# A change to a kernel

A Trainium2 kernel in raw Bass. Each change is traced through the code before it is run; then its result is given, and at the end why.

## The inputs

The reference program's inputs, by name, type and shape:

~~~text
x: float32 [8, 512, 256]
cond_1024: float32 [8, 256]
L0_cond_router_w: float32 [8, 256]
L0_cond_router_t_w: float32 [8, 256]
L0_cond_router_bias: float32 [8]
L0_cond_sw1: float32 [512, 256]
L0_cond_sw3: float32 [512, 256]
L0_cond_sw2: float32 [256, 512]
L0_cond_rw1: float32 [8, 128, 256]
L0_cond_rw2: float32 [8, 256, 128]
L1_cond_W1: float32 [256, 256]
L1_cond_b1: float32 [256]
L1_cond_W2: float32 [256, 256]
L1_cond_b2: float32 [256]
L2_cond_base_up: float32 [256, 256]
L2_cond_base_down: float32 [256, 256]
L2_cond_ln_gamma: float32 [256]
L2_cond_ln_beta: float32 [256]
L2_cond_W1: float32 [256, 256]
L2_cond_bias1: float32 [256]
L2_cond_W2: float32 [256, 8192]
L2_cond_bias2: float32 [8192]
L3_cond_Wxz: float32 [256, 256]
L3_cond_bxz: float32 [256]
L3_cond_Whz: float32 [256, 256]
L3_cond_bhz: float32 [256]
L3_cond_Wxr: float32 [256, 256]
L3_cond_bxr: float32 [256]
L3_cond_Whr: float32 [256, 256]
L3_cond_bhr: float32 [256]
L3_cond_Wxh: float32 [256, 256]
L3_cond_bxh: float32 [256]
L3_cond_Whh: float32 [256, 256]
L3_cond_bhh: float32 [256]
L3_cond_Whq: float32 [256, 256]
L3_cond_bhq: float32 [256]
~~~

## The kernel

This version passes the check below. Parts that the changes do not touch are left out, as marked.

~~~python
from contextlib import ExitStack
import numpy as np
import concourse.bass as bass
from concourse import mybir
ALU = mybir.AluOpType
ACT = mybir.ActivationFunctionType
F32 = mybir.dt.float32
BF16 = mybir.dt.bfloat16
U32 = mybir.dt.uint32
AX_X = mybir.AxisListType.X
P = 128
B, T, D = 8, 512, 256
KC = D // P
TOK = P
STEPS = TOK // B
BLOCKS = T // STEPS
HS = 512
EXPERTS, HR = 8, 128
RANK = 8
BR = B * RANK
ADAPT = 4 * RANK * D
PARTS = 3
GATE_OPS = 13
Z, R, H = range(3)
EPS_GATE, EPS_LN = 1e-9, 1e-5
def count(m, per, extra=0):
    return m[0] * (2 * per) + ((m[1] + 1) * per + extra)
def pair_count(m, per):
    return m[0] * per + (m[1] // 2 + 1) * per
def step_count(m, s):
    return m[0] * (2 * STEPS) + (m[1] * STEPS + s + 1)
def token_start(m):
    return m[0] * (2 * TOK) + m[1] * TOK
def build(nc, a, out):
    with ExitStack() as ctx:
        def sb(name, shape, dt=F32):
            return ctx.enter_context(nc.sbuf_tensor(name, shape, dt))
        def ps(name, shape=(P, 512), dt=F32):
            return ctx.enter_context(nc.psum_tensor(name, list(shape), dt))
        def sem(name):
            return ctx.enter_context(nc.semaphore(name))
# ... lines 42 to 55 left out
        aw2 = sb("aw2", [P, KC, ADAPT])
        lnab = sb("lnab", [P, 3, KC])
        abias = sb("abias", [BR, 4, D])
        wx = sb("wx", [P, 3, KC, D])
        wh = sb("wh", [P, 3, KC, D])
        wrest = sb("wrest", [P, 3, KC, D])
        whp = sb("whp", [P, PARTS, 3, KC, D], BF16)
        wq = sb("wq", [P, KC, D])
        wqh = sb("wqh", [P, KC, D])
        bx = sb("bx", [P, 3, KC])
        bh = sb("bh", [P, 3, KC])
        bxh = sb("bxh", [P, 3, KC])
        bq = sb("bq", [P, KC])
        ident = sb("ident", [P, P])
        identb = sb("identb", [P, P], BF16)
# ... lines 71 to 73 left out
        condT = cond_tok[:, :, 0:B]
# ... lines 75 to 114 left out
        um = sb("um", [BR, TOK])
        vm = sb("vm", [BR, TOK])
        x3 = sb("x3", [P, 2, KC, TOK])
        xp = aw2[:, 0, 0:2 * PARTS * 3 * KC * TOK].rearrange("p (u a g k t) -> p u a g k t", u=2, a=PARTS, g=3, k=KC)
        hist = aw2[:, 1, 0:2 * PARTS * KC * TOK].rearrange("p (u a k t) -> p u a k t", u=2, a=PARTS, k=KC)
        rh = sb("rh", [P, PARTS, KC, B])
        rg = sb("rg", [P, KC, B])
        zg = sb("zg", [P, KC, B])
        zsum = sb("zsum", [P, KC, B])
        zh = sb("zh", [P, KC, B])
        ht = sb("ht", [P, KC, B])
        fresh = sb("fresh", [P, KC, B])
        osb = sb("osb", [P, KC, TOK])
        xpv = xp.bitcast(BF16)
        histv = hist.bitcast(BF16)
        rhv = rh[:].bitcast(BF16)
        def xp_part(par, part, g, s):
            return xpv[:, par, part, g, :, 2 * s * B + 1:2 * (s + 1) * B:2]
        def xp_all(par, g, s):
            return xpv[:, par, :, g, :, 2 * s * B + 1:2 * (s + 1) * B:2].rearrange("p a k c -> p k a c")
        def hist_part(par, part, k, s):
            return histv[:, par, part, k, 2 * s * B + 1:2 * (s + 1) * B:2]
        def hist_all(par, k, s):
            return histv[:, par, :, k, 2 * s * B + 1:2 * (s + 1) * B:2]
        def before(par, s):
            return (par, s - 1) if s else (1 - par, STEPS - 1)
        p_r, p_z, p_h = ps("p_r"), ps("p_z"), ps("p_h")
        bank = [ps(f"bank{i}") for i in range(5)]
        A1, A3, E47, D4, E5 = bank
        pr = p_r[:, 0:KC * B].rearrange("p (k c) -> p k c", k=KC)
        ph = p_h[:, 0:KC * B].rearrange("p (k c) -> p k c", k=KC)
        pz = p_z[:, 0:KC * PARTS * B].rearrange("p (k a c) -> p k a c", k=KC, a=PARTS)
        y_ps = D4[:, 0:KC * TOK].rearrange("p (k t) -> p k t", k=KC)
        score_ps = D4[:, 0:EXPERTS]
        l0_ps = E5[:, 0:KC * TOK].rearrange("p (k t) -> p k t", k=KC)
        mid_ps = E5[:, 0:KC * TOK].rearrange("p (k t) -> p k t", k=KC)
        low_ps = E5[0:BR, KC * TOK:(KC + 1) * TOK]
        proj_ps = E5[:, :].rearrange("p (g k t) -> p g k t", g=2, k=KC)
        cond_in, l1_in, ad_in, ad2_in, l0_in, l0r_in, l2_in, rec_in, const_in, wx_in = (
            sem(n) for n in ("cond_in", "l1_in", "ad_in", "ad2_in", "l0_in", "l0r_in", "l2_in", "rec_in",
                             "const_in", "wx_in"))
        abias_in, bias_in, wq_in, setup_pool = (sem(n) for n in ("abias_in", "bias_in", "wq_in", "setup_pool"))
        x_in = [sem("x_in0"), sem("x_in1")]
        stored = sem("stored")
        low_in = sem("low_in")
        split_w, setup_pe, setup_act, setup_dve, wrow_dve, adapt_pe, lowT_pe, ready_dve = (
            sem(n) for n in ("split_w", "setup_pe", "setup_act", "setup_dve", "wrow_dve", "adapt_pe", "lowT_pe",
                             "ready_dve"))
# ... lines 163 to 171 left out
         score_in, gating, sa_done, gs_done, pe47_done, ge47_done, pe03_done, ge03_done,
         x1_done, x2_done, um_done, g2_done, vm_done, x3_done, rz_mid, rz_low, h_mid_x,
         h_low_x, out_done) = (sem(n) for n in names)
        (r_done, z_done, h_done, rg_done, zg_done, ht_done, rh_hi, rh_mid, rh_low, zsum_done, zh_done,
         fresh_done, st_hi, st_mid, st_low) = (
            sem(n) for n in ("r_done", "z_done", "h_done", "rg_done", "zg_done", "ht_done", "rh_hi",
                             "rh_mid", "rh_low", "zsum_done", "zh_done", "fresh_done", "st_hi", "st_mid", "st_low"))
        block = ctx.enter_context(nc.Block())
        def blocks(eng, body):
            body((0, 0), 0, False, True, True)
            with eng.Fori(0, (BLOCKS - 4) // 2) as j:
                body((j, 1), 1, True, True, True)
                body((j, 2), 0, True, True, True)
            body((0, BLOCKS - 3), 1, True, True, True)
            body((0, BLOCKS - 2), 0, True, True, False)
            body((0, BLOCKS - 1), 1, True, False, False)
        def later(m, d):
            return (m[0], m[1] + d)
# ... lines 190 to 215 left out
        def _(pool):
# ... lines 217 to 228 left out
            pool.dma_start(bh[:], a["bh"]).then_inc(bias_in, 16)
            pool.dma_start(bq[:], a["bq"]).then_inc(bias_in, 16)
            for b in range(B):
                pool.dma_start(abias[b * RANK:(b + 1) * RANK], a["abias"]).then_inc(abias_in, 16)
            pool.wait_ge(setup_dve, 3)
            pool.tensor_tensor(lnv[:, 2:3], lnv[:, 0:1], lnv[:, 1:2], ALU.pow).then_inc(setup_pool, 1)
            pool.wait_ge(rec_in, 48)
            for g, scale in ((Z, 0.5), (R, 0.5), (H, 0.25)):
                pool.tensor_scalar(wrest[:, g], wh[:, g], scale, None, ALU.mult).then_inc(split_w, 1)
            pool.wait_ge(split_w, 3)
            pool.tensor_copy(whp[:, 0], wrest[:]).then_inc(split_w, 1)
            pool.wait_ge(split_w, 4)
            pool.tensor_tensor(wh[:], wrest[:], whp[:, 0], ALU.subtract).then_inc(split_w, 1)
            pool.wait_ge(split_w, 5)
            pool.tensor_copy(whp[:, 1], wh[:]).then_inc(split_w, 1)
            pool.wait_ge(split_w, 6)
            pool.tensor_tensor(wrest[:], wh[:], whp[:, 1], ALU.subtract).then_inc(split_w, 1)
            pool.wait_ge(split_w, 7)
            pool.tensor_copy(whp[:, 2], wrest[:]).then_inc(split_w, 1)
            pool.wait_ge(wq_in, 16)
            pool.tensor_scalar(wqh[:], wq[:], 0.5, None, ALU.mult).then_inc(split_w, 1)
            def exp_scores(m):
                pool.wait_ge(score_in, count(m, 1))
                pool.tensor_tensor(expn[:], euler[:], score[:], ALU.pow).then_inc(score_exp, 1)
            pool.memset(euler[:], float(np.e)).then_inc(setup_pool, 1)
            pool.wait_ge(setup_pool, 2)
            exp_scores((0, 0))
            def xcols(m):
                at = token_start(m)
                return at if type(at) is int else pool.snap(at)
            def load_x(at, par):
                pool.dma_start(xt[:, par], a["xT"][:, :, bass.ds(at, TOK)]).then_inc(x_in[par], 16)
            def store(m):
                at = xcols(m)
                pool.wait_ge(out_done, count(m, 1))
                pool.dma_start(out[:, :, bass.ds(at, TOK)], osb[:]).then_inc(stored, 16)
# ... lines 265 to 267 left out
            def body(m, par, has_y, has_l23, has_l0):
                if has_l0 and not (type(m[0]) is int and m[1] + 3 >= BLOCKS):
                    x_block = xcols(later(m, 3))
                    pool.wait_ge(x1_done, count(later(m, 1), 1))
                    load_x(x_block, 1 - par)
                if has_y:
                    store(later(m, -1))
                if has_l0:
                    exp_scores(later(m, 2))
# ... lines 277 to 280 left out
        def _(pe):
            def mm(o, w, x, start, stop):
                return pe.matmul(o, w, x, start=start, stop=stop, skip_group_check=True)
            def scores(m, par):
                pe.wait_ge(x_in[par], pair_count(m, 16))
                for k in range(KC):
                    i = mm(score_ps, xt[:, par, k], rw[:, k], k == 0, k == KC - 1)
                i.then_inc(scores_done, 1)
# ... lines 289 to 302 left out
            def l0_out(half, kind, chunks, start=False, done=None):
                for c in chunks:
                    w = sw2 if kind == "s" else rw2
                    g = gs[:, c * TOK:(c + 1) * TOK] if kind == "s" else ge[:, c // 4, c % 4 * TOK:(c % 4 + 1) * TOK]
                    i = mm(l0_ps[:, half], w[:, c, half * P:(half + 1) * P], g, start and c == chunks[0], False)
                if done is not None:
                    i.then_inc(done, 1)
# ... lines 310 to 336 left out
            def project(par, slot, g, half, done=None):
                for k in range(KC):
                    i = mm(proj_ps[:, slot, half], wx[:, g, k, half * P:(half + 1) * P], x3[:, par, k],
                           k == 0, k == KC - 1)
                if done is not None:
                    i.then_inc(done, 1)
            def y_out(m, par, waited):
                pe.wait_ge(st_hi, step_count(m, STEPS - 1) + 1)
                for half in range(KC):
                    for k in range(KC):
                        i = mm(y_ps[:, half], wqh[:, k, half * P:(half + 1) * P], hist[:, par, 0, k], k == 0, k == KC - 1)
                i.then_inc(y_done, 1)
            def inject(p_, par, g, s):
                for part in range(PARTS):
                    mm(p_, identb[:], xp_part(par, part, g, s), part == 0, False)
            def recur(p_, g, parts, done):
                for part, (ready, at, view) in enumerate(parts):
                    pe.wait_ge(ready, at)
                    for wpart in range(PARTS - part):
                        for half in range(KC):
                            for k in range(KC):
                                i = mm(p_[:, half], whp[:, wpart, g, k, half * P:(half + 1) * P], view(k), False,
                                       part == PARTS - 1)
                i.then_inc(done, 1)
            def step(m, par, s, first_in_block):
                n = step_count(m, s)
                bp, bs = before(par, s)
                if first_in_block:
                    pe.wait_ge(h_low_x, count(m, 1))
                    pe.wait_ge(rz_low, count(m, 1))
                    inject(pr, par, R, s)
                recur(pr, R, [(q, n, lambda k, part=part: hist_part(bp, part, k, bs))
                              for part, q in enumerate((st_hi, st_mid, st_low))], r_done)
                mm(pz, identb[:], xp_all(par, Z, s), True, False)
                for wpart in range(PARTS):
                    for half in range(KC):
                        for k in range(KC):
                            i = mm(pz[:, half], whp[:, wpart, Z, k, half * P:(half + 1) * P], hist_all(bp, k, bs),
                                   False, wpart == PARTS - 1)
                i.then_inc(z_done, 1)
                inject(ph, par, H, s)
            def step_end(m, par, s):
                n = step_count(m, s)
                recur(ph, H, [(q, n, lambda k, part=part: rhv[:, part, k, 1::2])
                              for part, q in enumerate((rh_hi, rh_mid, rh_low))], h_done)
                if s + 1 < STEPS:
                    inject(pr, par, R, s + 1)
            def between(m, par, s, has_y, has_l23, has_l0):
                m1, m2 = later(m, 1), later(m, 2)
                q = 1 - par
                if has_l23:
# ... lines 388 to 447 left out
                        l0_out(1, "r", (0, 1, 2, 3), done=l0_done)
            def body(m, par, has_y, has_l23, has_l0):
                for s in range(STEPS):
                    step(m, par, s, s == 0)
                    step_end(m, par, s)
                    between(m, par, s, has_y, has_l23, has_l0)
            pe.wait_ge(cond_in, 32)
# ... lines 455 to 482 left out
            def l0_whole_a(m, par):
                scores(m, par)
                up_chunks(A1, sw1, par, range(4), a1_done, True)
                up_chunks(A3, sw3, par, range(4), a3_done, True)
                pe.wait_ge(l0r_in, 48)
                up_chunks(E47, rw1, par, range(4, 8), ex47_done, True)
                pe.wait_ge(sa_done, count(m, 1))
                up_chunks(A1, rw1, par, range(0, 4), ex03_done, True)
            def l0_whole_b(m, par):
                spread_gates(m, D4, (4, 5, 6, 7), cb47_done, True)
                pe.wait_ge(gs_done, count(m, 1))
                spread_gates(m, A3, (0, 1, 2, 3), cb03_done, True)
                l0_out(0, "s", (0, 1, 2, 3), start=True)
                l0_out(1, "s", (0, 1, 2, 3))
                pe.wait_ge(ge47_done, count(m, 1))
                l0_out(0, "r", (4, 5, 6, 7))
                l0_out(1, "r", (4, 5, 6, 7))
                pe.wait_ge(ge03_done, count(m, 1))
                l0_out(0, "r", (0, 1, 2, 3))
                l0_out(1, "r", (0, 1, 2, 3), done=l0_done)
            pe.wait_ge(setup_dve, 10)
            l0_whole_a((0, 0), 0)
            pe.wait_ge(ad2_in, 32)
            pe.wait_ge(setup_act, 2)
            for c in range(ADAPT // 512):
                if c >= 3:
# ... lines 509 to 536 left out
            project(0, 0, H, 1, projh_done)
            pe.wait_ge(xph_done, 1)
            l0_whole_b((0, 1), 1)
            pe.wait_ge(split_w, 9)
            blocks(pe, body)
            y_out((0, BLOCKS - 1), 1, True)
        @block.scalar
        def _(act):
            def func(o, i, f, **kw):
                return act.activation(o, i, f, **kw)
            def tanh_a1(m):
                act.wait_ge(a1_done, count(m, 1))
                func(sig1[:], A1[:, :], ACT.Tanh, scale=0.5).then_inc(a1_sig, 1)
            def gelu_experts(m, group, p_, ready, done):
                act.wait_ge(ready, count(m, 1))
                func(pe_e[:, group], p_[:, :], ACT.Gelu).then_inc(done, 1)
            def gelu_mid(m):
                act.wait_ge(mid_done, count(m, 1))
                func(g2[:], mid_ps, ACT.Gelu).then_inc(g2_done, 1)
            def evacuate(m, par, slot, g, ready, done=None):
                act.wait_ge(ready, count(m, 1))
                for half in range(KC):
                    i = func(xp[:, par, 0, g, half], proj_ps[:, slot, half], ACT.Identity, bias=bxh[:, g, half:half + 1])
                if done is not None:
                    i.then_inc(done, 1)
            def after(m, par, s, has_y, has_l23, has_l0):
                m1, m2 = later(m, 1), later(m, 2)
                q = 1 - par
                if has_l23:
                    if s == 1:
                        gelu_mid(m1)
                    if s == 7:
                        evacuate(m1, q, 0, R, projrz_done)
                    if s == 8:
                        evacuate(m1, q, 1, Z, projrz_done, xprz_done)
                    if s == 10:
                        evacuate(m1, q, 0, H, projh_done, xph_done)
                if has_l0:
                    if s == 5:
                        tanh_a1(m2)
                    if s == 9:
                        gelu_experts(m2, 1, E47, ex47_done, pe47_done)
                    if s == 11:
                        gelu_experts(m2, 0, A1, ex03_done, pe03_done)
            def body(m, par, has_y, has_l23, has_l0):
                for s in range(STEPS):
                    n = step_count(m, s)
                    act.wait_ge(r_done, n)
                    func(rg[:], pr, ACT.Tanh, scale=0.5).then_inc(rg_done, 1)
                    act.wait_ge(zsum_done, n)
                    func(zg[:], zsum[:], ACT.Tanh, scale=0.5).then_inc(zg_done, 1)
                    act.wait_ge(h_done, n)
                    func(ht[:], ph, ACT.Tanh).then_inc(ht_done, 1)
                    after(m, par, s, has_y, has_l23, has_l0)
            act.wait_ge(setup_dve, 6)
            func(l1sig[:], l1pre[:], ACT.Tanh, scale=0.5).then_inc(setup_act, 1)
            act.wait_ge(setup_pe, 5)
            for half in range(KC):
                i = func(ah[:, half], E5[:, half * B:(half + 1) * B], ACT.Gelu, bias=lnab[:, 2, half:half + 1])
# ... lines 596 to 602 left out
            tanh_a1(m1)
            gelu_mid(m0)
            gelu_experts(m1, 1, E47, ex47_done, pe47_done)
            act.wait_ge(setup_dve, 10)
            evacuate(m0, 0, 0, R, projrz_done)
            evacuate(m0, 0, 1, Z, projrz_done, xprz_done)
            evacuate(m0, 0, 0, H, projh_done, xph_done)
# ... lines 610 to 612 left out
        def _(dve):
            def add_router_bias(m):
                dve.wait_ge(scores_done, count(m, 1))
                dve.scalar_tensor_tensor(score[:], score_ps, -1.0, tbias[:], ALU.mult, ALU.subtract)\
                   .then_inc(score_in, 1)
            def gate_op(m, k):
                if k == 0:
                    dve.wait_ge(score_exp, count(m, 1))
                    i = dve.tensor_scalar(exp1[:], expn[:], 1.0, None, ALU.add)
                else:
                    dve.wait_ge(gating, count(m, GATE_OPS, k - GATE_OPS))
                if k in (3, 4):
                    dve.memset(holder[:], 0.0)
                if k == 1:
                    i = dve.reciprocal(sg[:], exp1[:])
                if k == 2:
                    i = dve.tensor_tensor(sel[:], sg[:], rbias[:], ALU.add)
                if k == 3:
                    i = dve.max(top8[:], sel[:])
                if k == 4:
                    i = dve.max_index(idx[:], top8[:], sel[:])
                if k == 5:
                    i = dve.tensor_copy(idxf[:], idx[:, 0:2])
                if k == 6:
                    i = dve.tensor_scalar(first[:], iota[:], idxf[:, 0:1], None, ALU.is_equal)
                if k == 7:
                    i = dve.scalar_tensor_tensor(chosen[:], iota[:], idxf[:, 1:2], first[:], ALU.is_equal, ALU.add)
                if k == 8:
                    i = dve.scalar_tensor_tensor(ssel[:], sg[:], 1.0, chosen[:], ALU.mult, ALU.mult,
                                                 accum_out=den[:, 0:1])
                if k == 9:
                    dve.tensor_scalar(den[:, 1:2], den[:, 0:1], EPS_GATE, 2.0, ALU.is_gt, ALU.mult)
                    i = dve.tensor_scalar(den[:, 2:3], den[:, 0:1], EPS_GATE, None, ALU.add)
                if k == 10:
                    dve.tensor_scalar(den[:, 3:4], den[:, 1:2], -0.5, 1.0, ALU.mult, ALU.add)
                    i = dve.reciprocal(den[:, 2:3], den[:, 2:3])
                if k == 11:
                    i = dve.tensor_scalar(scaled[:], ssel[:], den[:, 2:3], den[:, 1:2], ALU.mult, ALU.mult)
                if k == 12:
                    i = dve.scalar_tensor_tensor(comb[:], chosen[:], den[:, 3:4], scaled[:], ALU.mult, ALU.add)
                i.then_inc(gating, 1)
            def silu_a1(m):
                dve.wait_ge(a1_sig, count(m, 1))
                dve.scalar_tensor_tensor(sa[:], sig1[:], 1.0, A1[:, :], ALU.add, ALU.mult).then_inc(sa_done, 1)
            def times_a3(m):
                dve.wait_ge(a3_done, count(m, 1))
                dve.wait_ge(sa_done, count(m, 1))
                dve.tensor_tensor(gs[:], sa[:], A3[:, :], ALU.mult).then_inc(gs_done, 1)
            def times_gate(m, group, p_, ready, mine, done):
                dve.wait_ge(ready, count(m, 1))
                dve.wait_ge(mine, count(m, 1))
                dve.tensor_tensor(ge[:, group], pe_e[:, group], p_[:, :], ALU.mult).then_inc(done, 1)
            def finish_l0(m, par):
                dve.wait_ge(l0_done, count(m, 1))
                dve.scalar_tensor_tensor(x1[:], l0_ps, 1.0 / 6.0, xt[:, par], ALU.mult, ALU.add).then_inc(x1_done, 1)
            def l1(m):
                dve.wait_ge(x1_done, count(m, 1))
                g = gate2[:].unsqueeze(2).to_broadcast([P, KC, STEPS, B])
                dve.tensor_tensor(x2[:].rearrange("p k (t b) -> p k t b", b=B),
                                  x1[:].rearrange("p k (t b) -> p k t b", b=B), g, ALU.mult).then_inc(x2_done, 1)
            def keep_own(m, dst, ready, done):
                dve.wait_ge(ready, count(m, 1))
                dve.tensor_tensor(dst[:], own[:], low_ps, ALU.mult).then_inc(done, 1)
            def finish_l2(m, par):
                dve.wait_ge(l2_done, count(m, 1))
                dve.scalar_tensor_tensor(x3[:, par], x2[:], 2.0, mid_ps, ALU.mult, ALU.add).then_inc(x3_done, 1)
# ... lines 679 to 694 left out
            def early(m, par, s, has_y, has_l23, has_l0):
                m1, m2 = later(m, 1), later(m, 2)
                q = 1 - par
                if has_l23:
                    if s == 0:
                        finish_l0(m1, q)
                    if s == 1:
                        keep_own(m1, um, u_done, um_done)
                    if s == 4:
                        keep_own(m1, vm, v_done, vm_done)
                    if s == 5:
                        finish_l2(m1, q)
                    if s == 9:
                        split(q, 1, (Z, H), [(xprz_done, count(m1, 1))], rz_mid)
                    if s == 11:
                        split(q, 2, (Z, H), [(rz_mid, count(m1, 1))], rz_low)
                if has_y and s == 2:
                    y_add(later(m, -1), q)
                if has_l0:
                    if s == 3:
                        add_router_bias(m2)
                    if s == 4:
                        gate_op(m2, 0)
                    if s == 6:
                        silu_a1(m2)
                    if s == 5:
                        gate_op(m2, 2)
                    if s == 7:
                        gate_op(m2, 6)
                    if s == 8:
                        times_a3(m2)
                    if s == 10:
                        gate_op(m2, 11)
                    if s == 12:
                        times_gate(m2, 1, D4, cb47_done, pe47_done, ge47_done)
                    if s == 14:
                        times_gate(m2, 0, A3, cb03_done, pe03_done, ge03_done)
            def late(m, par, s, has_y, has_l23, has_l0):
                m1, m2 = later(m, 1), later(m, 2)
                q = 1 - par
                if has_l23:
                    if s == 0:
                        l1(m1)
                    if s == 13:
                        split(q, 1, (H, H + 1), [(xph_done, count(m1, 1))], h_mid_x)
                    if s == 14:
                        split(q, 2, (H, H + 1), [(h_mid_x, count(m1, 1))], h_low_x)
                if has_l0:
                    for at, k in ((4, 1), (5, 3), (6, 4), (6, 5), (7, 7), (8, 8), (9, 9), (9, 10), (10, 12)):
                        if s == at:
                            gate_op(m2, k)
            def body(m, par, has_y, has_l23, has_l0):
                for s in range(STEPS):
                    n = step_count(m, s)
                    bp, bs = before(par, s)
                    old = hist[:, bp, 0, :, bs * B:(bs + 1) * B]
                    cols = slice(s * B, (s + 1) * B)
                    hi = slice(2 * s * B + 1, 2 * (s + 1) * B, 2)
                    early(m, par, s, has_y, has_l23, has_l0)
                    dve.wait_ge(rg_done, n)
                    dve.scalar_tensor_tensor(rh[:, 0], rg[:], 1.0, old, ALU.add, ALU.mult).then_inc(rh_hi, 1)
                    dve.wait_ge(rh_hi, n)
                    dve.tensor_tensor(rh[:, 1], rh[:, 0], rhv[:, 0, :, 1::2], ALU.subtract).then_inc(rh_mid, 1)
                    dve.wait_ge(rh_mid, n)
                    dve.tensor_tensor(rh[:, 2], rh[:, 1], rhv[:, 1, :, 1::2], ALU.subtract).then_inc(rh_low, 1)
                    dve.wait_ge(z_done, n)
                    dve.tensor_reduce(zsum[:], pz.rearrange("p k a c -> p k c a"), AX_X, ALU.add).then_inc(zsum_done, 1)
                    late(m, par, s, has_y, has_l23, has_l0)
                    dve.wait_ge(zg_done, n)
                    dve.scalar_tensor_tensor(zh[:], zg[:], 1.0, old, ALU.add, ALU.mult).then_inc(zh_done, 1)
                    dve.wait_ge(ht_done, n)
                    dve.scalar_tensor_tensor(fresh[:], zg[:], -1.0, ht[:], ALU.add, ALU.mult).then_inc(fresh_done, 1)
                    dve.wait_ge(zh_done, n)
                    dve.wait_ge(fresh_done, n)
                    dve.scalar_tensor_tensor(hist[:, par, 0, :, cols], zh[:], 0.5, fresh[:], ALU.mult, ALU.subtract)\
                       .then_inc(st_hi, 1)
                    dve.wait_ge(st_hi, n + 1)
                    dve.tensor_tensor(hist[:, par, 1, :, cols], hist[:, par, 0, :, cols], histv[:, par, 0, :, hi],
                                      ALU.subtract).then_inc(st_mid, 1)
                    dve.wait_ge(st_mid, n + 1)
                    dve.tensor_tensor(hist[:, par, 2, :, cols], hist[:, par, 1, :, cols], histv[:, par, 1, :, hi],
                                      ALU.subtract).then_inc(st_low, 1)
            c_ = [0]
            def link(i):
                c_[0] += 1
                i.then_inc(setup_dve, 1)
                dve.wait_ge(setup_dve, c_[0])
            dve.wait_ge(cond_in, 32)
# ... lines 783 to 808 left out
            link(dve.tensor_scalar(gate2[:], l1sig[:], 0.5, 2.5, ALU.mult, ALU.add))
            dve.wait_ge(bias_in, 16 * 3)
            dve.tensor_copy(identb[:], ident[:])
            link(dve.tensor_tensor(bxh[:], bx[:], bh[:], ALU.add))
            def gates_whole(m):
                for k in range(GATE_OPS):
                    gate_op(m, k)
            def l0_whole_a(m):
                add_router_bias(m)
                gates_whole(m)
                silu_a1(m)
                times_a3(m)
            def l0_whole_b(m):
                times_gate(m, 1, D4, cb47_done, pe47_done, ge47_done)
                times_gate(m, 0, A3, cb03_done, pe03_done, ge03_done)
            m0, m1 = (0, 0), (0, 1)
            dve.wait_ge(const_in, 64)
            l0_whole_a(m0)
            for c in range(ADAPT // 512):
                dve.wait_ge(adapt_pe, c + 1)
                dve.tensor_copy(wrow[:, c * 512:(c + 1) * 512], (p_r, p_z, p_h)[c % 3][0:B, :]).then_inc(wrow_dve, 1)
            last = slice((STEPS - 1) * B, STEPS * B)
            lhi = slice(2 * (STEPS - 1) * B + 1, 2 * STEPS * B, 2)
            dve.tensor_scalar(hist[:, 1, 0, :, last], condT, 2.0, None, ALU.mult).then_inc(st_hi, 1)
            dve.wait_ge(st_hi, 1)
            dve.tensor_tensor(hist[:, 1, 1, :, last], hist[:, 1, 0, :, last], histv[:, 1, 0, :, lhi],
                              ALU.subtract).then_inc(st_mid, 1)
            dve.wait_ge(st_mid, 1)
            dve.tensor_tensor(hist[:, 1, 2, :, last], hist[:, 1, 1, :, last], histv[:, 1, 1, :, lhi],
                              ALU.subtract).then_inc(st_low, 1)
            l0_whole_b(m0)
            finish_l0(m0, 0)
            l1(m0)
# ... lines 842 to 858 left out
def kernel(**inputs):
# ... lines 860 to 862 left out
    def rows(w):
        return np.ascontiguousarray(w.reshape(-1, P, w.shape[-1]).transpose(1, 0, 2))
    def vec(v):
        return v.reshape(KC, P).T
# ... lines 867 to 870 left out
    arrays = {
# ... lines 872 to 891 left out
        "iota": np.tile(np.arange(EXPERTS, dtype=np.float32), (P, 1)),
# ... lines 893 to 896 left out
    for name, v in arrays.items():
        v = np.ascontiguousarray(v)
        feeds[f"in_{name}"] = v
        handles[name] = nc.dram_tensor(f"in_{name}", v.shape, mybir.dt.from_np(v.dtype), kind="ExternalInput").ap()
    out = nc.dram_tensor("out_0", (P, KC, T * B), F32, kind="ExternalOutput").ap()
# ... lines 902 to 906 left out
~~~

## The check

Each version is built for the chip and then run in the instruction-level simulator with its race detector on. The run must end, and the outputs must be finite and agree with the reference within bounds. A version can fail by a data race, a semaphore race, a deadlock, NaN or inf, wrong values, a read of memory that it has not written, or a refusal by the build. The simulator fills memory that was never written with NaN and refuses most reads of bytes that still belong to an earlier tile.

## Change 1, to the kernel above

~~~diff
--- before.py
+++ after.py
@@ -6,8 +6,10 @@
 ACT = mybir.ActivationFunctionType
 F32 = mybir.dt.float32
 BF16 = mybir.dt.bfloat16
+F16 = mybir.dt.float16
 U32 = mybir.dt.uint32
 AX_X = mybir.AxisListType.X
+AX_XY = mybir.AxisListType.XY
 P = 128
 B, T, D = 8, 512, 256
 KC = D // P
@@ -19,10 +21,14 @@
 RANK = 8
 BR = B * RANK
 ADAPT = 4 * RANK * D
-PARTS = 3
+XPARTS = 3
+HPARTS = 2
+W_TOP, S_TOP = 14, 12
 GATE_OPS = 13
 Z, R, H = range(3)
 EPS_GATE, EPS_LN = 1e-9, 1e-5
+LEAST_PEAK = 2.0 ** -40
+EXPONENT_BITS = 0x7F800000
 def count(m, per, extra=0):
     return m[0] * (2 * per) + ((m[1] + 1) * per + extra)
 def pair_count(m, per):
@@ -59,7 +65,7 @@
         wx = sb("wx", [P, 3, KC, D])
         wh = sb("wh", [P, 3, KC, D])
         wrest = sb("wrest", [P, 3, KC, D])
-        whp = sb("whp", [P, PARTS, 3, KC, D], BF16)
+        whp = sb("whp", [P, HPARTS, 3, KC, D], F16)
         wq = sb("wq", [P, KC, D])
         wqh = sb("wqh", [P, KC, D])
         bx = sb("bx", [P, 3, KC])
@@ -115,9 +121,24 @@
         um = sb("um", [BR, TOK])
         vm = sb("vm", [BR, TOK])
         x3 = sb("x3", [P, 2, KC, TOK])
-        xp = aw2[:, 0, 0:2 * PARTS * 3 * KC * TOK].rearrange("p (u a g k t) -> p u a g k t", u=2, a=PARTS, g=3, k=KC)
-        hist = aw2[:, 1, 0:2 * PARTS * KC * TOK].rearrange("p (u a k t) -> p u a k t", u=2, a=PARTS, k=KC)
-        rh = sb("rh", [P, PARTS, KC, B])
+        xp = aw2[:, 0, 0:2 * XPARTS * 3 * KC * TOK].rearrange("p (u a g k t) -> p u a g k t", u=2, a=XPARTS, g=3, k=KC)
+        hist = aw2[:, 1, 0:2 * KC * TOK].rearrange("p (u k t) -> p u k t", u=2, k=KC)
+        state = sb("state", [P, KC, HPARTS, B], F16)
+        rh = sb("rh", [P, KC, B])
+        rhp = sb("rhp", [P, KC, HPARTS, B], F16)
+        peak = sb("peak", [P, 4])
+        peak4 = sb("peak4", [4, 1])
+        peakd = sb("peakd", [4, 4])
+        ones4 = sb("ones4", [4, P])
+        power = sb("power", [P, 4])
+        inv = sb("inv", [P, 4])
+        wscale = sb("wscale", [P, 3])
+        sscale = sb("sscale", [P, 1])
+        xscale = sb("xscale", [P, 3])
+        unscale = sb("unscale", [P, 3])
+        qscale = sb("qscale", [P, 1])
+        sscale2 = sb("sscale2", [P, 1])
+        zm = sb("zm", [P, KC, B])
         rg = sb("rg", [P, KC, B])
         zg = sb("zg", [P, KC, B])
         zsum = sb("zsum", [P, KC, B])
@@ -126,16 +147,8 @@
         fresh = sb("fresh", [P, KC, B])
         osb = sb("osb", [P, KC, TOK])
         xpv = xp.bitcast(BF16)
-        histv = hist.bitcast(BF16)
-        rhv = rh[:].bitcast(BF16)
         def xp_part(par, part, g, s):
             return xpv[:, par, part, g, :, 2 * s * B + 1:2 * (s + 1) * B:2]
-        def xp_all(par, g, s):
-            return xpv[:, par, :, g, :, 2 * s * B + 1:2 * (s + 1) * B:2].rearrange("p a k c -> p k a c")
-        def hist_part(par, part, k, s):
-            return histv[:, par, part, k, 2 * s * B + 1:2 * (s + 1) * B:2]
-        def hist_all(par, k, s):
-            return histv[:, par, :, k, 2 * s * B + 1:2 * (s + 1) * B:2]
         def before(par, s):
             return (par, s - 1) if s else (1 - par, STEPS - 1)
         p_r, p_z, p_h = ps("p_r"), ps("p_z"), ps("p_h")
@@ -143,7 +156,7 @@
         A1, A3, E47, D4, E5 = bank
         pr = p_r[:, 0:KC * B].rearrange("p (k c) -> p k c", k=KC)
         ph = p_h[:, 0:KC * B].rearrange("p (k c) -> p k c", k=KC)
-        pz = p_z[:, 0:KC * PARTS * B].rearrange("p (k a c) -> p k a c", k=KC, a=PARTS)
+        pz = p_z[:, 0:KC * HPARTS * B].rearrange("p (k a c) -> p k a c", k=KC, a=HPARTS)
         y_ps = D4[:, 0:KC * TOK].rearrange("p (k t) -> p k t", k=KC)
         score_ps = D4[:, 0:EXPERTS]
         l0_ps = E5[:, 0:KC * TOK].rearrange("p (k t) -> p k t", k=KC)
@@ -153,7 +166,8 @@
         cond_in, l1_in, ad_in, ad2_in, l0_in, l0r_in, l2_in, rec_in, const_in, wx_in = (
             sem(n) for n in ("cond_in", "l1_in", "ad_in", "ad2_in", "l0_in", "l0r_in", "l2_in", "rec_in",
                              "const_in", "wx_in"))
-        abias_in, bias_in, wq_in, setup_pool = (sem(n) for n in ("abias_in", "bias_in", "wq_in", "setup_pool"))
+        abias_in, bias_in, wq_in, setup_pool, peaks_dve, peaks_pe, scales_done = (
+            sem(n) for n in ("abias_in", "bias_in", "wq_in", "setup_pool", "peaks_dve", "peaks_pe", "scales_done"))
         x_in = [sem("x_in0"), sem("x_in1")]
         stored = sem("stored")
         low_in = sem("low_in")
@@ -172,10 +186,10 @@
          score_in, gating, sa_done, gs_done, pe47_done, ge47_done, pe03_done, ge03_done,
          x1_done, x2_done, um_done, g2_done, vm_done, x3_done, rz_mid, rz_low, h_mid_x,
          h_low_x, out_done) = (sem(n) for n in names)
-        (r_done, z_done, h_done, rg_done, zg_done, ht_done, rh_hi, rh_mid, rh_low, zsum_done, zh_done,
-         fresh_done, st_hi, st_mid, st_low) = (
-            sem(n) for n in ("r_done", "z_done", "h_done", "rg_done", "zg_done", "ht_done", "rh_hi",
-                             "rh_mid", "rh_low", "zsum_done", "zh_done", "fresh_done", "st_hi", "st_mid", "st_low"))
+        (r_done, z_done, h_done, rg_done, zg_done, ht_done, rh_hi, rh_all, rh_low, zsum_done, zm_done,
+         fresh_done, st_hi, st_all, st_low) = (
+            sem(n) for n in ("r_done", "z_done", "h_done", "rg_done", "zg_done", "ht_done", "rh_hi", "rh_all",
+                             "rh_low", "zsum_done", "zm_done", "fresh_done", "st_hi", "st_all", "st_low"))
         block = ctx.enter_context(nc.Block())
         def blocks(eng, body):
             body((0, 0), 0, False, True, True)
@@ -232,21 +246,15 @@
                 pool.dma_start(abias[b * RANK:(b + 1) * RANK], a["abias"]).then_inc(abias_in, 16)
             pool.wait_ge(setup_dve, 3)
             pool.tensor_tensor(lnv[:, 2:3], lnv[:, 0:1], lnv[:, 1:2], ALU.pow).then_inc(setup_pool, 1)
-            pool.wait_ge(rec_in, 48)
-            for g, scale in ((Z, 0.5), (R, 0.5), (H, 0.25)):
-                pool.tensor_scalar(wrest[:, g], wh[:, g], scale, None, ALU.mult).then_inc(split_w, 1)
+            pool.wait_ge(scales_done, 1)
+            for g in range(3):
+                pool.tensor_scalar(wrest[:, g], wh[:, g], wscale[:, g:g + 1], None, ALU.mult).then_inc(split_w, 1)
             pool.wait_ge(split_w, 3)
             pool.tensor_copy(whp[:, 0], wrest[:]).then_inc(split_w, 1)
             pool.wait_ge(split_w, 4)
-            pool.tensor_tensor(wh[:], wrest[:], whp[:, 0], ALU.subtract).then_inc(split_w, 1)
-            pool.wait_ge(split_w, 5)
-            pool.tensor_copy(whp[:, 1], wh[:]).then_inc(split_w, 1)
-            pool.wait_ge(split_w, 6)
-            pool.tensor_tensor(wrest[:], wh[:], whp[:, 1], ALU.subtract).then_inc(split_w, 1)
-            pool.wait_ge(split_w, 7)
-            pool.tensor_copy(whp[:, 2], wrest[:]).then_inc(split_w, 1)
+            pool.tensor_tensor(whp[:, 1], wrest[:], whp[:, 0], ALU.subtract).then_inc(split_w, 1)
             pool.wait_ge(wq_in, 16)
-            pool.tensor_scalar(wqh[:], wq[:], 0.5, None, ALU.mult).then_inc(split_w, 1)
+            pool.tensor_scalar(wqh[:], wq[:], qscale[:], None, ALU.mult).then_inc(split_w, 1)
             def exp_scores(m):
                 pool.wait_ge(score_in, count(m, 1))
                 pool.tensor_tensor(expn[:], euler[:], score[:], ALU.pow).then_inc(score_exp, 1)
@@ -341,46 +349,52 @@
                 if done is not None:
                     i.then_inc(done, 1)
             def y_out(m, par, waited):
-                pe.wait_ge(st_hi, step_count(m, STEPS - 1) + 1)
+                pe.wait_ge(st_all, step_count(m, STEPS - 1) + 1)
                 for half in range(KC):
                     for k in range(KC):
-                        i = mm(y_ps[:, half], wqh[:, k, half * P:(half + 1) * P], hist[:, par, 0, k], k == 0, k == KC - 1)
+                        i = mm(y_ps[:, half], wqh[:, k, half * P:(half + 1) * P], hist[:, par, k], k == 0, k == KC - 1)
                 i.then_inc(y_done, 1)
-            def inject(p_, par, g, s):
-                for part in range(PARTS):
-                    mm(p_, identb[:], xp_part(par, part, g, s), part == 0, False)
-            def recur(p_, g, parts, done):
-                for part, (ready, at, view) in enumerate(parts):
-                    pe.wait_ge(ready, at)
-                    for wpart in range(PARTS - part):
-                        for half in range(KC):
-                            for k in range(KC):
-                                i = mm(p_[:, half], whp[:, wpart, g, k, half * P:(half + 1) * P], view(k), False,
-                                       part == PARTS - 1)
-                i.then_inc(done, 1)
-            def step(m, par, s, first_in_block):
+            def inject(p_, par, g, s, start=True):
+                for part in range(XPARTS):
+                    mm(p_, identb[:], xp_part(par, part, g, s), start and part == 0, False)
+            def recur(p_, g, wpart, view, part, last=None):
+                for half in range(KC):
+                    for k in range(KC):
+                        i = mm(p_[:, half], whp[:, wpart, g, k, half * P:(half + 1) * P], view[:, k, part], False,
+                               last is not None)
+                if last is not None:
+                    i.then_inc(last, 1)
+            def step(m, par, s):
                 n = step_count(m, s)
-                bp, bs = before(par, s)
-                if first_in_block:
+                if s == 0:
                     pe.wait_ge(h_low_x, count(m, 1))
                     pe.wait_ge(rz_low, count(m, 1))
                     inject(pr, par, R, s)
-                recur(pr, R, [(q, n, lambda k, part=part: hist_part(bp, part, k, bs))
-                              for part, q in enumerate((st_hi, st_mid, st_low))], r_done)
-                mm(pz, identb[:], xp_all(par, Z, s), True, False)
-                for wpart in range(PARTS):
+                pe.wait_ge(st_hi, n)
+                recur(pr, R, 0, state, 0)
+                recur(pr, R, 1, state, 0)
+                inject(ph, par, H, s)
+                pe.wait_ge(st_low, n)
+                recur(pr, R, 0, state, 1, r_done)
+                for part in range(HPARTS):
+                    mm(pz[:, :, part], identb[:], xp_part(par, part, Z, s), part == 0, False)
+                mm(pz[:, :, 0], identb[:], xp_part(par, 2, Z, s), False, False)
+                for wpart in range(HPARTS):
                     for half in range(KC):
                         for k in range(KC):
-                            i = mm(pz[:, half], whp[:, wpart, Z, k, half * P:(half + 1) * P], hist_all(bp, k, bs),
-                                   False, wpart == PARTS - 1)
+                            i = mm(p_z[:, half * HPARTS * B:(half + 1) * HPARTS * B],
+                                   whp[:, wpart, Z, k, half * P:(half + 1) * P],
+                                   state[:, k].rearrange("p a c -> p (a c)"), False, wpart == HPARTS - 1)
                 i.then_inc(z_done, 1)
-                inject(ph, par, H, s)
             def step_end(m, par, s):
                 n = step_count(m, s)
-                recur(ph, H, [(q, n, lambda k, part=part: rhv[:, part, k, 1::2])
-                              for part, q in enumerate((rh_hi, rh_mid, rh_low))], h_done)
+                pe.wait_ge(rh_hi, n)
+                recur(ph, H, 0, rhp, 0)
+                recur(ph, H, 1, rhp, 0)
                 if s + 1 < STEPS:
                     inject(pr, par, R, s + 1)
+                pe.wait_ge(rh_low, n)
+                recur(ph, H, 0, rhp, 1, h_done)
             def between(m, par, s, has_y, has_l23, has_l0):
                 m1, m2 = later(m, 1), later(m, 2)
                 q = 1 - par
@@ -448,7 +462,7 @@
                         l0_out(1, "r", (0, 1, 2, 3), done=l0_done)
             def body(m, par, has_y, has_l23, has_l0):
                 for s in range(STEPS):
-                    step(m, par, s, s == 0)
+                    step(m, par, s)
                     step_end(m, par, s)
                     between(m, par, s, has_y, has_l23, has_l0)
             pe.wait_ge(cond_in, 32)
@@ -502,6 +516,11 @@
                 l0_out(1, "r", (0, 1, 2, 3), done=l0_done)
             pe.wait_ge(setup_dve, 10)
             l0_whole_a((0, 0), 0)
+            pe.wait_ge(peaks_dve, 5)
+            mm(p_r[0:4, 0:P], peak[:], ident[:], True, True).then_inc(peaks_pe, 1)
+            pe.wait_ge(peaks_dve, 7)
+            mm(p_z[:, 0:4], ones4[:], peakd[:], True, True).then_inc(peaks_pe, 1)
+            pe.wait_ge(scales_done, 1)
             pe.wait_ge(ad2_in, 32)
             pe.wait_ge(setup_act, 2)
             for c in range(ADAPT // 512):
@@ -537,7 +556,7 @@
             project(0, 0, H, 1, projh_done)
             pe.wait_ge(xph_done, 1)
             l0_whole_b((0, 1), 1)
-            pe.wait_ge(split_w, 9)
+            pe.wait_ge(split_w, 6)
             blocks(pe, body)
             y_out((0, BLOCKS - 1), 1, True)
         @block.scalar
@@ -556,7 +575,8 @@
             def evacuate(m, par, slot, g, ready, done=None):
                 act.wait_ge(ready, count(m, 1))
                 for half in range(KC):
-                    i = func(xp[:, par, 0, g, half], proj_ps[:, slot, half], ACT.Identity, bias=bxh[:, g, half:half + 1])
+                    i = func(xp[:, par, 0, g, half], proj_ps[:, slot, half], ACT.Identity, bias=bxh[:, g, half:half + 1],
+                             scale=xscale[:, g:g + 1])
                 if done is not None:
                     i.then_inc(done, 1)
             def after(m, par, s, has_y, has_l23, has_l0):
@@ -582,11 +602,11 @@
                 for s in range(STEPS):
                     n = step_count(m, s)
                     act.wait_ge(r_done, n)
-                    func(rg[:], pr, ACT.Tanh, scale=0.5).then_inc(rg_done, 1)
+                    func(rg[:], pr, ACT.Tanh, scale=unscale[:, R:R + 1]).then_inc(rg_done, 1)
                     act.wait_ge(zsum_done, n)
-                    func(zg[:], zsum[:], ACT.Tanh, scale=0.5).then_inc(zg_done, 1)
+                    func(zg[:], zsum[:], ACT.Tanh, scale=unscale[:, Z:Z + 1]).then_inc(zg_done, 1)
                     act.wait_ge(h_done, n)
-                    func(ht[:], ph, ACT.Tanh).then_inc(ht_done, 1)
+                    func(ht[:], ph, ACT.Tanh, scale=unscale[:, H:H + 1]).then_inc(ht_done, 1)
                     after(m, par, s, has_y, has_l23, has_l0)
             act.wait_ge(setup_dve, 6)
             func(l1sig[:], l1pre[:], ACT.Tanh, scale=0.5).then_inc(setup_act, 1)
@@ -603,7 +623,7 @@
             tanh_a1(m1)
             gelu_mid(m0)
             gelu_experts(m1, 1, E47, ex47_done, pe47_done)
-            act.wait_ge(setup_dve, 10)
+            act.wait_ge(scales_done, 1)
             evacuate(m0, 0, 0, R, projrz_done)
             evacuate(m0, 0, 1, Z, projrz_done, xprz_done)
             evacuate(m0, 0, 0, H, projh_done, xph_done)
@@ -747,33 +767,29 @@
                 for s in range(STEPS):
                     n = step_count(m, s)
                     bp, bs = before(par, s)
-                    old = hist[:, bp, 0, :, bs * B:(bs + 1) * B]
-                    cols = slice(s * B, (s + 1) * B)
-                    hi = slice(2 * s * B + 1, 2 * (s + 1) * B, 2)
+                    old = hist[:, bp, :, bs * B:(bs + 1) * B]
+                    new = hist[:, par, :, s * B:(s + 1) * B]
                     early(m, par, s, has_y, has_l23, has_l0)
                     dve.wait_ge(rg_done, n)
-                    dve.scalar_tensor_tensor(rh[:, 0], rg[:], 1.0, old, ALU.add, ALU.mult).then_inc(rh_hi, 1)
-                    dve.wait_ge(rh_hi, n)
-                    dve.tensor_tensor(rh[:, 1], rh[:, 0], rhv[:, 0, :, 1::2], ALU.subtract).then_inc(rh_mid, 1)
-                    dve.wait_ge(rh_mid, n)
-                    dve.tensor_tensor(rh[:, 2], rh[:, 1], rhv[:, 1, :, 1::2], ALU.subtract).then_inc(rh_low, 1)
+                    dve.scalar_tensor_tensor(rhp[:, :, 0], rg[:], 1.0, old, ALU.add, ALU.mult).then_inc(rh_hi, 1)
+                    dve.scalar_tensor_tensor(rh[:], rg[:], 1.0, old, ALU.add, ALU.mult).then_inc(rh_all, 1)
+                    dve.wait_ge(rh_all, n)
+                    dve.tensor_tensor(rhp[:, :, 1], rh[:], rhp[:, :, 0], ALU.subtract).then_inc(rh_low, 1)
                     dve.wait_ge(z_done, n)
                     dve.tensor_reduce(zsum[:], pz.rearrange("p k a c -> p k c a"), AX_X, ALU.add).then_inc(zsum_done, 1)
                     late(m, par, s, has_y, has_l23, has_l0)
                     dve.wait_ge(zg_done, n)
-                    dve.scalar_tensor_tensor(zh[:], zg[:], 1.0, old, ALU.add, ALU.mult).then_inc(zh_done, 1)
+                    dve.scalar_tensor_tensor(zh[:], zg[:], 1.0, old, ALU.add, ALU.mult)
+                    dve.tensor_scalar(zm[:], zg[:], -1.0, sscale[:], ALU.add, ALU.mult).then_inc(zm_done, 1)
+                    dve.wait_ge(zm_done, n)
                     dve.wait_ge(ht_done, n)
-                    dve.scalar_tensor_tensor(fresh[:], zg[:], -1.0, ht[:], ALU.add, ALU.mult).then_inc(fresh_done, 1)
-                    dve.wait_ge(zh_done, n)
+                    dve.tensor_tensor(fresh[:], zm[:], ht[:], ALU.mult).then_inc(fresh_done, 1)
                     dve.wait_ge(fresh_done, n)
-                    dve.scalar_tensor_tensor(hist[:, par, 0, :, cols], zh[:], 0.5, fresh[:], ALU.mult, ALU.subtract)\
+                    dve.scalar_tensor_tensor(state[:, :, 0], zh[:], 0.5, fresh[:], ALU.mult, ALU.subtract)\
                        .then_inc(st_hi, 1)
-                    dve.wait_ge(st_hi, n + 1)
-                    dve.tensor_tensor(hist[:, par, 1, :, cols], hist[:, par, 0, :, cols], histv[:, par, 0, :, hi],
-                                      ALU.subtract).then_inc(st_mid, 1)
-                    dve.wait_ge(st_mid, n + 1)
-                    dve.tensor_tensor(hist[:, par, 2, :, cols], hist[:, par, 1, :, cols], histv[:, par, 1, :, hi],
-                                      ALU.subtract).then_inc(st_low, 1)
+                    dve.scalar_tensor_tensor(new, zh[:], 0.5, fresh[:], ALU.mult, ALU.subtract).then_inc(st_all, 1)
+                    dve.wait_ge(st_all, n + 1)
+                    dve.tensor_tensor(state[:, :, 1], new, state[:, :, 0], ALU.subtract).then_inc(st_low, 1)
             c_ = [0]
             def link(i):
                 c_[0] += 1
@@ -810,6 +826,40 @@
             dve.wait_ge(bias_in, 16 * 3)
             dve.tensor_copy(identb[:], ident[:])
             link(dve.tensor_tensor(bxh[:], bx[:], bh[:], ALU.add))
+            def find_scales():
+                dve.memset(ones4[:], 1.0)
+                dve.wait_ge(rec_in, 48)
+                for g in range(3):
+                    dve.tensor_reduce(peak[:, g:g + 1], wh[:, g], AX_XY, ALU.max, apply_absolute_value=True)\
+                       .then_inc(peaks_dve, 1)
+                dve.tensor_reduce(peak[:, 3:4], condT, AX_XY, ALU.max, apply_absolute_value=True).then_inc(peaks_dve, 1)
+                dve.wait_ge(peaks_dve, 4)
+                dve.tensor_scalar(peak[:, 3:4], peak[:, 3:4], 1.0, None, ALU.max).then_inc(peaks_dve, 1)
+                dve.wait_ge(peaks_pe, 1)
+                dve.tensor_reduce(peak4[:], p_r[0:4, 0:P], AX_X, ALU.max).then_inc(peaks_dve, 1)
+                dve.wait_ge(peaks_dve, 6)
+                dve.tensor_scalar(peakd[:], ident[0:4, 0:4], peak4[:], None, ALU.mult).then_inc(peaks_dve, 1)
+                dve.wait_ge(peaks_pe, 2)
+                dve.tensor_scalar(inv[:], p_z[:, 0:4], LEAST_PEAK, None, ALU.max).then_inc(peaks_dve, 1)
+                dve.wait_ge(peaks_dve, 8)
+                dve.tensor_scalar(power[:].bitcast(U32), inv[:].bitcast(U32), EXPONENT_BITS, None, ALU.bitwise_and)\
+                   .then_inc(peaks_dve, 1)
+                dve.wait_ge(peaks_dve, 9)
+                dve.reciprocal(inv[:], power[:]).then_inc(peaks_dve, 1)
+                dve.wait_ge(peaks_dve, 10)
+                dve.tensor_scalar(wscale[:], inv[:, 0:3], 2.0 ** W_TOP, None, ALU.mult)
+                dve.tensor_scalar(sscale[:], inv[:, 3:4], 2.0 ** S_TOP, None, ALU.mult)
+                dve.tensor_scalar(qscale[:], power[:, 3:4], 0.5 * 2.0 ** -S_TOP, None, ALU.mult)
+                for g, times, half in ((Z, 2.0, 0.5), (R, 2.0, 0.5), (H, 4.0, 1.0)):
+                    top = 2.0 ** (W_TOP + S_TOP) * times
+                    dve.tensor_scalar(xscale[:, g:g + 1], inv[:, g:g + 1], inv[:, 3:4], top, ALU.mult, ALU.mult)
+                    i = dve.tensor_scalar(unscale[:, g:g + 1], power[:, g:g + 1], power[:, 3:4], half / top,
+                                          ALU.mult, ALU.mult)
+                i.then_inc(peaks_dve, 1)
+                dve.wait_ge(peaks_dve, 11)
+                for g in range(3):
+                    i = dve.tensor_scalar(bxh[:, g], bxh[:, g], xscale[:, g:g + 1], None, ALU.mult)
+                i.then_inc(scales_done, 1)
             def gates_whole(m):
                 for k in range(GATE_OPS):
                     gate_op(m, k)
@@ -824,18 +874,17 @@
             m0, m1 = (0, 0), (0, 1)
             dve.wait_ge(const_in, 64)
             l0_whole_a(m0)
+            find_scales()
             for c in range(ADAPT // 512):
                 dve.wait_ge(adapt_pe, c + 1)
                 dve.tensor_copy(wrow[:, c * 512:(c + 1) * 512], (p_r, p_z, p_h)[c % 3][0:B, :]).then_inc(wrow_dve, 1)
-            last = slice((STEPS - 1) * B, STEPS * B)
-            lhi = slice(2 * (STEPS - 1) * B + 1, 2 * STEPS * B, 2)
-            dve.tensor_scalar(hist[:, 1, 0, :, last], condT, 2.0, None, ALU.mult).then_inc(st_hi, 1)
-            dve.wait_ge(st_hi, 1)
-            dve.tensor_tensor(hist[:, 1, 1, :, last], hist[:, 1, 0, :, last], histv[:, 1, 0, :, lhi],
-                              ALU.subtract).then_inc(st_mid, 1)
-            dve.wait_ge(st_mid, 1)
-            dve.tensor_tensor(hist[:, 1, 2, :, last], hist[:, 1, 1, :, last], histv[:, 1, 1, :, lhi],
-                              ALU.subtract).then_inc(st_low, 1)
+            dve.tensor_scalar(sscale2[:], sscale[:], 2.0, None, ALU.mult).then_inc(peaks_dve, 1)
+            dve.wait_ge(peaks_dve, 12)
+            last = hist[:, 1, :, (STEPS - 1) * B:STEPS * B]
+            dve.tensor_scalar(state[:, :, 0], condT, sscale2[:], None, ALU.mult).then_inc(st_hi, 1)
+            dve.tensor_scalar(last, condT, sscale2[:], None, ALU.mult).then_inc(st_all, 1)
+            dve.wait_ge(st_all, 1)
+            dve.tensor_tensor(state[:, :, 1], last, state[:, :, 0], ALU.subtract).then_inc(st_low, 1)
             l0_whole_b(m0)
             finish_l0(m0, 0)
             l1(m0)
~~~

### Trace

1. The diff in order.
 - Constants: `PARTS` becomes `XPARTS` 3 and `HPARTS` 2; `W_TOP`, `S_TOP`, `LEAST_PEAK` and `EXPONENT_BITS` are new.
 - Buffers: `whp` shrinks to two F16 parts; `hist` loses its part axis; `state` and `rhp` (F16), `peak`, `peak4`, `peakd`, `ones4`, the scale tiles and `zm` are new.
 - PSUM: `pz` becomes k, 2, 8 columns in bank `p_z`.
 - Semaphores: `peaks_dve`, `peaks_pe`, `scales_done`, `rh_all`, `zm_done`, `st_all` are new; `rh_mid`, `zh_done`, `st_mid` go.
 - Pool: the wait on `rec_in` becomes one on `scales_done`; there are six `split_w` increments instead of nine.
 - PE: `y_out`, `inject`, `recur`, `step`, `step_end` change; two peak matmuls go to `p_r` and `p_z`; the wait becomes `split_w` 6.
 - ACT: scales come from `xscale` and `unscale`; `scales_done` is waited on before `evacuate`.
 - DVE: the recurrent body is rewritten; `find_scales()` is called after `l0_whole_a(m0)`; the initial state is rewritten.

2. Does the single-buffered `state` get overwritten while PE reads it? At step n DVE writes `state[:, :, 0]` after `ht_done` n. ACT gives that after `h_done` n, on the last `recur(ph, ...)` matmul, which PE issues after the R and Z matmuls that read `state`. The Trainium skill (TensorE) states that matmuls complete in program order, so those reads are over. `rhp` at n+1 is written after the same `ht_done` n.

3. Are `zh` and `rhp[:, :, 0]`, now without their own waits, read too early? `zh` precedes `zm` on DVE, whose queue is strict FIFO, and `zm_done` n is waited on before `fresh`. `rhp[:, :, 0]` precedes the `rh_all` instruction, and `dve.wait_ge(rh_all, n)` stands before the subtraction. The pair `st_hi`/`st_all` has the same form with n+1. Closed by these waits.

4. The moved injections. `inject(ph, par, H, s)` now follows `pe.wait_ge(st_hi, n)`. The previous ACT read of `ph` gave `ht_done` n-1, which DVE waited on before that `st_hi`. `inject(pr, ..., s + 1)` follows `rh_hi` n, which comes after `rg_done` n, the end of the ACT read of `pr`. Both banks are free.

5. The has_written bits in `p_z`. Part 0 starts and clears the bank; it fills columns 0-7 and 16-23. Part 1 without start finds clear bits in 8-15 and 24-31 and overwrites. Part 2 adds to part 0. Each weight matmul covers 16 contiguous columns, matching `state[:, k]` flattened (a c). The sums are complete.

6. Scaling. power ≤ peak < 2·power, so a scaled weight stays below 2^15. State is 2h·2^12/power, below 2^14, and `rhp` is below 2^15, within F16. For Z: `wscale`·`sscale`·2 = 2^27/(power_g·power_3), equal to `xscale`. For H the factor is 4, and `unscale` inverts it with half 1.0. `qscale` = 0.5·power_3·2^-12 undoes the state scale. The values agree.

7. Peak matmuls. `peak` [128,4] against `ident` gives [4,128]; the row maximum gives `peak4`; `ones4` [4,128] against the diagonal `peakd` gives [128,4]. Increments of `peaks_dve`: 3 + 1 + 1 = 5, then 6, 7, 8, 9, 10, 11; each wait names the matching number, and 12 comes later with `sscale2`. PE waits for 5 and 7, DVE for `peaks_pe` 1 and 2. Consistent once `find_scales()` is reached.

8. Is `find_scales()` reached? DVE runs `l0_whole_a(m0)` first: `add_router_bias(m0)` gives `score_in` 1, then `gates_whole` calls `gate_op(m0, 0)`, whose first line is `dve.wait_ge(score_exp, count(m, 1))`. count((0,0),1) = 0 + 1·1 = 1. The increment comes from `exp_scores` on Pool: `pool.tensor_tensor(expn[:], ...).then_inc(score_exp, 1)`.

9. Where does Pool call it first? The Pool stream is: `bh` and `bq` DMAs, abias DMAs, wait `setup_dve` 3, the pow, then `pool.wait_ge(scales_done, 1)`, three `tensor_scalar`, `whp` copies, `wqh`, then `memset(euler)`, wait `setup_pool` 2, and only then `exp_scores((0, 0))`. The function is defined after the new wait, so the omitted Pool lines ahead of it cannot call it. Nothing printed elsewhere increments `score_exp`.

10. Who increments `scales_done`? Only the last instruction of `find_scales()`, on DVE, after `l0_whole_a(m0)` has returned. Pool waits for DVE's `scales_done`; DVE stands at `score_exp` ≥ 1, which Pool gives later in its stream. Before the change Pool waited there on `rec_in` 48, a DMA count, so DVE was not needed. The cycle has two members and holds on every schedule.

11. Could another engine break the cycle? PE finishes scores and up chunks, waits on `sa_done`, which DVE gives only after the gates, and so stops too. ACT can give `a1_sig` 1, which does not help. No clear or other increment of either semaphore is printed.

12. Remaining places. The bitwise-and takes an integer immediate on U32 views; the Trainium skill (DVE operands) says raw-bit mode takes an immediate as a raw 32-bit pattern. `between`, `split` and `y_add` are left out, and so are the issuers of the `rec_in` loads; nothing is assumed of them.

13. Weighing. The recurrent rewrite holds in its ordering and arithmetic. The certain fault is the setup cycle: Pool at `scales_done` 1 and DVE at `score_exp` 1, before block 0 begins. The forecast is that the run stops with engines waiting for ever.

Verdict before the run: it deadlocks (chance of passing: 3 in 100).

### Result

The version deadlocked.

~~~text
DeadlockException: Deadlock detected!
simulate(): machine quiescent with 63 timeline(s) still parked — deadlock:
  core 0 I-135: parked on SemWait { wait: SyncWait { sync_type: semaphore, id: 116, ant_name: Some("scales_done"), wait_mode: sem_ge_imm, wait_value: Some(1), wait_reg: None }, receive_overhead_ns: 35 }
  core 0 I-270: parked on SemWait { wait: SyncWait { sync_type: semaphore, id: 150, ant_name: Some("sa_done"), wait_mode: sem_ge_imm, wait_value: Some(1), wait_reg: None }, receive_overhead_ns: 29 }
[cut]
~~~

## Trying a fix

Steps 8 to 11 found this fault. The message parks core 0 I-135 on `scales_done` 1 and I-270 on `sa_done` 1, which DVE gives after the gates; the other timelines are cut. Pool must supply the first `score_exp` before waiting for `scales_done`; moving `find_scales()` alone would leave PE at `sa_done`.

~~~diff
--- before.py
+++ after.py
@@ -247,4 +247,11 @@
             pool.wait_ge(setup_dve, 3)
             pool.tensor_tensor(lnv[:, 2:3], lnv[:, 0:1], lnv[:, 1:2], ALU.pow).then_inc(setup_pool, 1)
+            def exp_scores(m):
+                pool.wait_ge(score_in, count(m, 1))
+                pool.tensor_tensor(expn[:], euler[:], score[:], ALU.pow).then_inc(score_exp, 1)
+            pool.wait_ge(setup_pool, 1)
+            pool.memset(euler[:], float(np.e)).then_inc(setup_pool, 1)
+            pool.wait_ge(setup_pool, 2)
+            exp_scores((0, 0))
             pool.wait_ge(scales_done, 1)
             for g in range(3):
@@ -256,10 +263,4 @@
             pool.wait_ge(wq_in, 16)
             pool.tensor_scalar(wqh[:], wq[:], qscale[:], None, ALU.mult).then_inc(split_w, 1)
-            def exp_scores(m):
-                pool.wait_ge(score_in, count(m, 1))
-                pool.tensor_tensor(expn[:], euler[:], score[:], ALU.pow).then_inc(score_exp, 1)
-            pool.memset(euler[:], float(np.e)).then_inc(setup_pool, 1)
-            pool.wait_ge(setup_pool, 2)
-            exp_scores((0, 0))
             def xcols(m):
                 at = token_start(m)
~~~

Pool now gives `score_exp` 1 first, so DVE can finish the gates, PE can pass `sa_done`, and both can exchange the peaks before `scales_done`. The totals of `setup_pool`, `score_exp` and `split_w` stay the same; the wait for `setup_pool` 1 keeps the memset behind the pow. The new risk is what the deadlock hid: the scale arithmetic, the F16 rounding and left-out users of changed buffers. The printed waits and counts agree, so a pass is likely. Chance of passing: 85 in 100.

The patched version passed the check.

The run confirms that the reordered Pool stream ends the cycle and that the change's arithmetic passes the check; the patched version was not run on a chip. The patch cures the fault and keeps the change. "Pool must supply" is too strong: moving `find_scales()` and PE's two peak matmuls ahead of the block-0 work would also break the cycle. The added `setup_pool` 1 wait stops the memset overlapping the pow.

## Why change 1 failed

The deciding rule comes from the code: each engine passes its waits in stream order, so a wait cannot depend on a result that needs something the same engine issues later. Before the change `pool.wait_ge(rec_in, 48)` stood there, a DMA count. The issuers are left out, but that version passed, so the late place of the Pool call did no harm. A chip would hang too, because its engines also run their own streams and meet only through semaphores.

The trace in hindsight. The forecast before the first run was right. Step 9 decided it, with steps 8 and 10, and step 11's account of PE is borne out by the message.

Step 11's remark on ACT rests on a left-out call of `tanh_a1` for block 0, and the outcome does not need it.

The patched version keeps the recurrent rewrite, the F16 splits and the peak matmuls unchanged. Its pass settles in the simulator, for the check's inputs, the doubts of steps 2 to 7 and the operand question of step 12. On a chip these are not run.

To carry over. When a change makes an engine wait for another engine's result, list everything that the waiting engine issues after that wait, and check that the other engine needs none of it, directly or through a third engine, before it gives that result.
